# A change to a kernel

A Trainium2 kernel in Tile for eight cores. Each change is traced through the code before it is run; then its result is given, and at the end why.

## The inputs

From the reference program:

~~~python
kernel_name = 'mk_adaln_d1_jaxref_r8_9bf67d'
~~~

The reference program's inputs, by name, type and shape, before any split over the cores:

~~~text
L0_attn_x: bfloat16 [4, 256, 256]
L0_attn_Wq: bfloat16 [256, 256]
L0_attn_bq: bfloat16 [256]
L0_attn_Wk: bfloat16 [256, 256]
L0_attn_bk: bfloat16 [256]
L0_attn_Wv: bfloat16 [256, 256]
L0_attn_bv: bfloat16 [256]
L0_attn_Wo: bfloat16 [256, 256]
L0_attn_bo: bfloat16 [256]
L0_ffn_gate_kernel: bfloat16 [256, 8]
L0_ffn_w0_kernel: bfloat16 [8, 256, 512]
L0_ffn_w1_kernel: bfloat16 [8, 256, 512]
L0_ffn_wo_kernel: bfloat16 [8, 512, 256]
L0_c: bfloat16 [4, 256]
L0_wmod: bfloat16 [256, 1536]
~~~

## The kernel

This version passes the check below.

~~~python
import concourse.bass as bass
from concourse import mybir
from concourse.libnrt import (
    PhysicalAddress,
    get_dma_mask_from_physical,
    logical_to_physical_core_id,
)
AF = mybir.ActivationFunctionType
ALU = mybir.AluOpType
AX = mybir.AxisListType
ET = mybir.EngineType
BF = mybir.dt.bfloat16
F32 = mybir.dt.float32
N_EXPERTS = 8
BANK = 2048
def input_shard_spec():
    batch = ("core_a", "core_b")
    return {"L0_attn_x": (batch, None, None), "L0_c": (batch, None)}
def kernel(tc, ins, outs):
    nc = tc.nc
    with (
        tc.sbuf_pool(name="sb", bufs=1) as sb,
        tc.psum_pool(name="ps", bufs=1) as ps,
        nc.allow_non_contiguous_dma(reason="bias and condition columns"),
        nc.allow_low_precision(reason="bf16 operands"),
    ):
        every = sb.tile([128, 8, 256], BF, name="every")
        with tc.manual_schedule(engines={ET.PE, ET.DVE, ET.Activation, ET.SP, ET.Pool}):
            mine, spid = compute(tc, nc, sb, ps, ins, outs)
        gather(tc, nc, every, mine, spid, outs[0])
def gather(tc, nc, every, mine, spid, out):
    with tc.collective(replica_groups=[list(range(8))], shared_outs=[every[:]], sems=1) as cc:
        (recv,) = cc.sems
        for arm in tc.SwitchCoreId([ET.Pool], n=256):
            rank = arm.logical % 8
            me = int(arm) % 128
            core = lambda r: logical_to_physical_core_id(arm.logical - rank + r, arm.node_id_4, trn_type="TRN2")
            if rank == 0:
                cc.wait_entry_barrier(synchronizes=[])
                total = sum(bin(get_dma_mask_from_physical(core(r), me)).count("1") for r in range(1, 8))
                cc.wait_inc(recv, total, acquire=[every[:]])
            else:
                pa = PhysicalAddress.from_phys(core(0))
                cc.remote_dma(
                    every[:, rank, :], mine[:], remote_sem=recv, pid=pa.pnc, routing_id=pa.rid,
                    dma_engine_mask=get_dma_mask_from_physical(me, core(0)),
                )
    o_view = out.rearrange("b (h p) d -> p (b h) d", p=128)
    nc.scalar.dma_start(out=o_view[:, 0, :], in_=mine[:])
    nc.sync.dma_start(out=o_view[:, 1:8, :], in_=every[:, 1:8, :], cond=spid == 0)
def rsqrt(dve, pool, out, var, tmp, mhalf):
    dve.tensor_scalar_add(tmp, var, 1e-5)
    pool.tensor_tensor(out, tmp, mhalf, op=ALU.pow)
def compute(tc, nc, sb, ps, ins, outs):
    pe, dve, act, pool = nc.tensor, nc.vector, nc.scalar, nc.gpsimd
    def bank(name, shape, b, dtype=F32):
        return ps.tile(shape, dtype, name=name, offset=b * BANK)
    def tile(name, shape, dtype=BF):
        return sb.tile(shape, dtype, name=name)
    x, c, wmod = ins["L0_attn_x"], ins["L0_c"], ins["L0_wmod"]
    x_sb = tile("x_sb", [128, 2, 256])
    nc.sync.dma_start(out=x_sb[:], in_=x[0].rearrange("(t p) d -> p t d", p=128))
    cT = tile("cT", [128, 2])
    act.dma_start(out=cT[:], in_=c[0].rearrange("(k p) -> p k", p=128))
    wm = tile("wm", [128, 2, 1536])
    wm_src = wmod.rearrange("(k p) n -> p k n", p=128)
    def load_mod(lo, hi):
        nc.sync.dma_start(out=wm[:, :, lo:hi], in_=wm_src[:, :, lo:hi])
    def load_w(name):
        t = tile("w" + name, [128, 2, 256])
        nc.sync.dma_start(out=t[:], in_=ins["L0_attn_W" + name].rearrange("(k p) n -> p k n", p=128))
        return t
    bpad = tile("bpad", [1, 2, 16, 32])
    brow = tile("brow", [1, 2, 256])
    def load_bpad(i, name):
        nc.sync.dma_start(out=bpad[:, i, :, 0:16], in_=ins["L0_attn_b" + name].rearrange("(h j) -> h j", j=16).unsqueeze(0))
    def load_b(i, name):
        nc.sync.dma_start(out=brow[:, i, :], in_=ins["L0_attn_b" + name][:].unsqueeze(0))
    warm = tile("warm", [128, 512])
    dve.memset(warm[:], 0.0)
    wq_pad = tile("wq_pad", [128, 2, 16, 32])
    wk_pad = tile("wk_pad", [128, 2, 16, 32])
    mpad = tile("mpad", [128, 4, 2, 4, 32])
    v_sb = tile("v_sb", [128, 2, 16, 17])
    one = tile("one", [1, 128])
    dve.memset(bpad[:, :, :, 16:32], 0.0)
    dve.memset(bpad[:, 1, :, 16:17], 1.0)
    dve.memset(one[:], 1.0)
    dve.memset(wk_pad[:], 0.0)
    dve.memset(wq_pad[:], 0.0)
    mhalf = tile("mhalf", [128, 2], F32)
    onef = tile("onef", [128, 1], F32)
    pool.memset(mhalf[:], -0.5)
    pool.memset(onef[:], 1.0)
    eps = tile("eps", [128, 1], F32)
    pool.memset(eps[:], 1e-5)
    ident = tile("ident", [128, 128])
    pool.memset(ident[:], 1.0)
    pool.affine_select(
        out=ident[:], in_=ident[:], compare_op=ALU.is_equal, fill=0.0, base=0,
        pattern=[[-1, 128]], channel_multiplier=1,
    )
    pool.memset(mpad[:], 0.0)
    pool.memset(v_sb[:, :, :, 16:17], 1.0)
    ppid = pe.partition_id()
    load_mod(0, 512)
    wk = load_w("k")
    wq = load_w("q")
    load_bpad(1, "k")
    load_bpad(0, "q")
    wv = load_w("v")
    load_mod(512, 1536)
    wo = load_w("o")
    load_b(0, "v")
    load_b(1, "o")
    gate = tile("gate", [128, 2, 8])
    nc.sync.dma_start(out=gate[:], in_=ins["L0_ffn_gate_kernel"].rearrange("(k p) n -> p k n", p=128))
    w0s, w1s, wos = ([tile(f"{n}_{e}", [128, k, m]) for e in range(N_EXPERTS)] for n, k, m in (("w0", 2, 512), ("w1", 2, 512), ("wo", 4, 256)))
    def load_e(n, t, e):
        nc.sync.dma_start(out=t[e][:], in_=ins[f"L0_ffn_{n}_kernel"][e].rearrange("(k p) n -> p k n", p=128))
    for e in range(N_EXPERTS):
        load_e("w0", w0s, e)
        load_e("w1", w1s, e)
        if e < 4:
            load_e("wo", wos, e)
        if e > 0 and e < 5:
            load_e("wo", wos, 3 + e)
    spid = nc.sync.partition_id()
    def warm_up(b, n, cols=512):
        w_ps = bank(f"warm_ps{b}", [128, 512], b)
        for _ in range(n):
            pe.matmul(w_ps[:, 0:cols], warm[:, 0:128], warm[:, 0:cols], start=True, stop=True)
    warm_up(7, 5)
    cth = tile("cth", [128, 2], F32)
    sc = tile("sc", [128, 2])
    act.activation(cth[:], cT[:], AF.Tanh, scale=0.5)
    st1 = tile("st1", [128, 2, 6], F32)
    mv1 = tile("mv1", [128, 2, 2], F32)
    ve1 = tile("ve1", [128, 2], F32)
    rs1 = tile("rs1", [128, 2], F32)
    dve.bn_stats(st1[:, 0, :], x_sb[:, 0, :])
    dve.bn_stats(st1[:, 1, :], x_sb[:, 1, :])
    dve.bn_aggr(mv1[:, 0, :], st1[:, 0, :])
    dve.bn_aggr(mv1[:, 1, :], st1[:, 1, :])
    dve.scalar_tensor_tensor(sc[:], cth[:], 1.0, cT[:], op0=ALU.add, op1=ALU.mult)
    rsqrt(dve, pool, rs1[:], mv1[:, :, 1], ve1[:], mhalf[:])
    xc = tile("xc", [128, 2, 256])
    dg = tile("dg", [128, 2, 128])
    dve.tensor_scalar(xc[:, 0, :], x_sb[:, 0, :], mv1[:, 0, 0:1], None, op0=ALU.subtract)
    dve.tensor_scalar(xc[:, 1, :], x_sb[:, 1, :], mv1[:, 1, 0:1], None, op0=ALU.subtract)
    for t in range(2):
        dve.tensor_scalar(dg[:, t, :], ident[:], rs1[:, t : t + 1], None, op0=ALU.mult)
    sc_bc = tile("sc_bc", [128, 2, 128])
    pool.tensor_copy(sc_bc[:], sc[:].unsqueeze(2).broadcast_to([128, 2, 128]))
    modT_ps = bank("modT_ps", [128, 8], 0)
    def mod_cols(dst, j0, j1):
        for j in range(j0, j1):
            for k in range(2):
                pe.matmul(dst[:, j - j0 : j - j0 + 1], wm[:, k, j * 128 : j * 128 + 128], sc[:, k : k + 1], start=k == 0, stop=k == 1)
    mod_cols(modT_ps, 0, 4)
    modT = tile("modT", [128, 8], F32)
    act.mul(modT[:, 0:2], modT_ps[:, 0:2], 0.5)
    act.activation(modT[:, 2:4], modT_ps[:, 2:4], AF.Identity, scale=0.5, bias=onef[:])
    dve.tensor_copy(wk_pad[:, :, :, 0:16], wk[:].rearrange("p k (h j) -> p k h j", j=16))
    dve.tensor_copy(wq_pad[:, :, :, 0:16], wq[:].rearrange("p k (h j) -> p k h j", j=16))
    warm_up(7, 1)
    warm_up(7, 1, 128)
    hT = tile("hT", [128, 2, 256])
    hT_ps = [bank(f"hT_ps{k}", [128, 256], 2 + k) for k in range(2)]
    for t in range(2):
        for k in (1, 0):
            pe.matmul(hT_ps[k][:, t * 128 : t * 128 + 128], xc[:, t, k * 128 : k * 128 + 128], dg[:, t, :], start=True, stop=True)
    act.activation(hT[:, 1, :], hT_ps[1][:], AF.Identity, scale=modT[:, 3:4], bias=modT[:, 1:2])
    dve.tensor_scalar(hT[:, 0, :], hT_ps[0][:], modT[:, 2:3], modT[:, 0:1], op0=ALU.mult, op1=ALU.add)
    own = bass.ds((ppid % 2) * 128, 128)
    q_ps = bank("q_ps", [128, 4, 128], 1)
    k_ps = [bank(f"k_ps{ch}", [128, 256], 4 + ch) for ch in range(4)]
    q_sb = tile("q_sb", [128, 4, 128])
    k_sb = tile("k_sb", [128, 4, 256])
    def head_cols(w, k, ch):
        return w[:, k, ch * 4 : ch * 4 + 4, :].rearrange("p h j -> p (h j)")
    def bias_row(b, ch):
        return bpad[:, b, ch * 4 : ch * 4 + 4, :].rearrange("o h j -> o (h j)")
    kb = tile("kb", [128, 4], F32)
    for ch in range(4):
        pe.matmul(modT_ps[:, 4 + ch : 5 + ch], bias_row(1, ch), one[:, 0:1], start=True, stop=True)
    dve.tensor_copy(kb[:], modT_ps[:, 4:8])
    pe.matmul(q_ps[:], warm[:, 0:128], warm[:], start=True, stop=False, skip_group_check=True)
    for ch in range(4):
        pe.matmul(q_ps[:, ch, :], bias_row(0, ch), one[:, 0:128], start=False, stop=False, skip_group_check=True)
    graw = tile("graw", [128, 2, 256], F32)
    gs = tile("gs", [128, 2, 256], F32)
    gt = tile("gt", [128, 2, 256], F32)
    g = tile("g", [128, 2, 256], F32)
    wo_ga = tile("wo_ga", [128, 2, 256])
    bo_ga = tile("bo_ga", [1, 256])
    def gate_cols(g_ps, j):
        for k in range(2):
            pe.matmul(g_ps, sc_bc[:, k, :], wm[:, k, j * 256 : j * 256 + 256], start=k == 0, stop=k == 1)
    def clamp(i, parts):
        if 0 in parts:
            pool.tensor_scalar(gs[:, i, :], graw[:, i, :], 0.0, 0.5, op0=ALU.is_ge, op1=ALU.subtract)
            pool.tensor_mul(gt[:, i, :], graw[:, i, :], gs[:, i, :])
        if 1 in parts:
            pool.tensor_scalar(gt[:, i, :], gt[:, i, :], 0.125, 4.0, op0=ALU.max, op1=ALU.mult)
        if 2 in parts:
            pool.tensor_mul(g[:, i, :], gt[:, i, :], gs[:, i, :])
    def q_proj(ch):
        for k in (1, 0):
            pe.matmul(q_ps[:, ch, :], head_cols(wq_pad, k, ch), hT[:, k, own], start=False, stop=k == 0, skip_group_check=True)
    def k_proj(ch):
        for k in (1, 0):
            pe.matmul(k_ps[ch][:], head_cols(wk_pad, k, ch), hT[:, k, :], start=k == 1, stop=k == 0)
    def k_copy(ch):
        if ch % 2 == 0:
            dve.tensor_scalar_add(k_sb[:, ch, :], k_ps[ch][:], kb[:, ch : ch + 1])
        else:
            act.activation(k_sb[:, ch, :], k_ps[ch][:], AF.Identity, bias=kb[:, ch : ch + 1])
    k_proj(0)
    k_proj(1)
    for ch in range(4):
        q_proj(ch)
    k_proj(2)
    k_proj(3)
    k_copy(0)
    k_copy(1)
    dve.tensor_copy(q_sb[:, 0:2, :], q_ps[:, 0:2, :])
    act.copy(q_sb[:, 2:4, :], q_ps[:, 2:4, :])
    k_copy(2)
    k_copy(3)
    s_ps = [bank(f"s_ps{i}", [128, 2, 2, 256], 2 * i) for i in range(4)]
    def scores(hf):
        for ch in range(4):
            for gr in (2, 3, 0, 1):
                r = slice(32 * gr, 32 * gr + 32)
                p = slice(64 * (ch % 2), 64 * (ch % 2) + 64)
                pe.matmul(
                    s_ps[2 * hf + gr // 2][p, gr % 2, ch // 2, :], q_sb[r, ch, 64 * hf : 64 * hf + 64], k_sb[r, ch, :],
                    start=True, stop=True,
                )
    scores(0)
    g_ps = bank("g_ps", [128, 2, 256], 4)
    gate_cols(g_ps[:, 0, :], 2)
    gate_cols(g_ps[:, 1, :], 5)
    act.mul(graw[:], g_ps[:], 0.5)
    clamp(0, (0,))
    v_ps = bank("v_ps", [128, 2, 256], 5)
    for t in range(2):
        for k in range(2):
            pe.matmul(v_ps[:, t, :], hT[:, k, t * 128 : t * 128 + 128], wv[:, k, :], start=k == 0, stop=k == 1)
    act.copy(v_sb[:, :, :, 0:16], v_ps[:].rearrange("p t (h j) -> p t h j", j=16))
    m2_ps = bank("m2_ps", [128, 6], 6)
    mod_cols(m2_ps[:, 0:4], 6, 10)
    for k in range(2):
        pe.matmul(m2_ps[:, 4 + k : 5 + k], brow[:, 0, k * 128 : k * 128 + 128], one[:, 0:1], start=True, stop=True)
    warm_up(7, 1)
    bvc = tile("bvc", [128, 2], F32)
    act.mul(modT[:, 4:6], m2_ps[:, 0:2], 0.5)
    act.activation(modT[:, 6:8], m2_ps[:, 2:4], AF.Identity, scale=0.5, bias=onef[:])
    act.copy(bvc[:], m2_ps[:, 4:6])
    rows = [slice(0, 64), slice(64, 128)]
    qm = tile("qm", [128, 2, 4, 64])
    pT = tile("pT", [128, 4, 2, 4, 2, 64])
    att = tile("att", [128, 256])
    attT = tile("attT", [128, 2, 128])
    rsum = tile("rsum", [128, 2, 4, 2], F32)
    def row_max(i):
        s = i % 2
        m_out = mpad[:, i, :, 2 * s : 2 * s + 2, 16].rearrange("p u g -> p g u")
        dve.tensor_reduce(m_out, s_ps[i][:], axis=AX.X, op=ALU.max, negate=True)
    def shift(i):
        hf, s = i // 2, i % 2
        m_ps = bank(f"m_ps{i}", [128, 4, 64], 2 * i)
        pe.matmul(m_ps[:], ident[:], q_sb[:, :, rows[hf]], start=True, stop=False, skip_group_check=True)
        for u in range(2):
            pe.matmul(
                m_ps[:, 2 * u : 2 * u + 2, :].rearrange("p j q -> p (j q)"), mpad[:, i, u].rearrange("p h j -> p (h j)"), ident[:],
                start=False, stop=True, skip_group_check=True,
            )
        (dve.tensor_copy if i == 3 else act.copy)(qm[rows[s], hf], m_ps[rows[s]])
    def shifted(i):
        hf, s = i // 2, i % 2
        st = bank(f"st_ps{i}", [128, 2, 4, 2, 64], 2 * i)
        for ch in range(4):
            for kc in range(2):
                for gg in range(2):
                    r = slice(64 * s + 32 * gg, 64 * s + 32 * gg + 32)
                    pe.matmul(st[:, gg, ch, kc, :], k_sb[r, ch, kc * 128 : kc * 128 + 128], qm[r, hf, ch, :], start=True, stop=True)
        return st
    def probs(i, st):
        act.activation(pT[:, i], st[:], AF.Exp, scale=1.0 / 16.0)
    o_ps = {}
    def weighted(i):
        hf, s = i // 2, i % 2
        o_ps[i] = bank(f"o_ps{i}", [128, 4, 2, 17], 2 * i)
        for ch in range(4):
            for gg in range(2):
                h = 4 * ch + 2 * s + gg
                for kc in range(2):
                    pe.matmul(o_ps[i][rows[hf], ch, gg, :], pT[:, i, gg, ch, kc, :], v_sb[:, kc, h, :], start=kc == 0, stop=kc == 1)
    def normalize(i):
        hf, s = i // 2, i % 2
        r = rows[hf]
        dve.reciprocal(rsum[r, s], o_ps[i][r, :, :, 16])
        a = att[r, :].rearrange("p (c s g d) -> p c s g d", c=4, s=2, g=2)[:, :, s]
        dve.tensor_mul(a, o_ps[i][r, :, :, 0:16], rsum[r, s].unsqueeze(3).broadcast_to([64, 4, 2, 16]))
    x1 = {}
    def x1_start(hf):
        x1[hf] = bank(f"x1_{hf}", [128, 256], 1 - hf)
        x_own = x_sb[:, bass.ds(ppid % 2, 1), :].rearrange("p o d -> p (o d)")
        pe.matmul(x1[hf][:], ident[:], x_own, start=True, stop=False, skip_group_check=True)
    def att_transpose(hf):
        r = rows[hf]
        t_ps = bank(f"t_ps{hf}", [128, 2, 64], 3 + 2 * hf, BF)
        for k in range(2):
            pe.transpose(t_ps[:, k, :], att[r, k * 128 : k * 128 + 128], ident[r, r])
        dve.tensor_tensor(attT[:, :, r], t_ps[:], bvc[:].unsqueeze(2).broadcast_to([128, 2, 64]), op=ALU.add)
    def x1_finish(hf):
        r = rows[hf]
        pe.matmul(x1[hf][r, :], one[:, 0:64], bo_ga[:], start=False, stop=False, skip_group_check=True)
        for k in range(2):
            pe.matmul(x1[hf][r, :], attT[:, k, r], wo_ga[:, k, :], start=False, stop=k == 1, skip_group_check=True)
    st2 = tile("st2", [128, 6], F32)
    mv2 = tile("mv2", [128, 2], F32)
    ve2 = tile("ve2", [128, 1], F32)
    rs2 = tile("rs2", [128, 1], F32)
    xc2 = tile("xc2", [128, 256])
    dg2 = tile("dg2", [128, 64])
    h2T = tile("h2T", [128, 2, 128])
    x1_sb = tile("x1_sb", [128, 256], F32)
    def stats(hf):
        r = rows[hf]
        dve.bn_stats(st2[r], x1[hf][r])
        dve.bn_aggr(mv2[r], st2[r])
        rsqrt(dve, pool, rs2[r], mv2[r, 1:2], ve2[r], mhalf[r, 0:1])
    def center(hf):
        r = rows[hf]
        dve.tensor_scalar(xc2[r], x1[hf][r], mv2[r, 0:1], None, op0=ALU.subtract)
    def diag(hf):
        r = rows[hf]
        dve.tensor_scalar(dg2[r], ident[r, r], rs2[r], None, op0=ALU.mult)
    def h2_transpose(hf):
        r = rows[hf]
        h2_ps = bank(f"h2_ps{hf}", [128, 2, 64], 3 - 2 * hf)
        for k in (1, 0):
            pe.matmul(h2_ps[:, k, :], xc2[r, k * 128 : k * 128 + 128], dg2[r], start=True, stop=True)
        act.activation(h2T[:, 1, r], h2_ps[:, 1, :], AF.Identity, scale=modT[:, 7:8], bias=modT[:, 5:6])
        dve.tensor_scalar(h2T[:, 0, r], h2_ps[:, 0, :], modT[:, 6:7], modT[:, 4:5], op0=ALU.mult, op1=ALU.add)
    N_SPLIT = 4
    h_banks = ((4, 5), (6, 7), (2, 3))
    its = [tile(f"it_{e}", [128, 4, 128]) for e in range(N_EXPERTS)]
    jobs = []
    def hidden(e, r=slice(0, 128)):
        n = r.stop - r.start
        b0, b1 = h_banks[len(jobs) % 3]
        h0 = bank(f"h0_{len(jobs)}", [128, 4, n], b0)
        h1 = bank(f"h1_{len(jobs)}", [128, 4, n], b1)
        jobs.append((e, r, n, h0, h1, len(jobs)))
        for h, ws in ((h0, w0s), (h1, w1s)):
            for m in range(4):
                for k in range(2):
                    pe.matmul(h[:, m, :], ws[e][:, k, m * 128 : m * 128 + 128], h2T[:, k, r], start=k == 0, stop=k == 1)
    def gated(j):
        e, r, n, h0, h1, _ = jobs[j]
        s0 = tile(f"s0_{j}", [128, 4, n])
        act.activation(s0[:], h0[:], AF.Silu)
        dve.tensor_mul(its[e][:, :, r], s0[:], h1[:])
    acc = tile("acc", [128, 256], F32)
    cw = tile("cw", [128, 8], F32)
    mine = tile("mine", [128, 256])
    w2g = {}
    def combine(e):
        y = bank(f"y_{e}", [128, 256], 4 if e == N_EXPERTS - 1 else e % 2)
        w2 = w2g.get(e, wos[e])
        for m in range(4):
            pe.matmul(y[:], its[e][:, m, :], w2[:, m, :], start=m == 0, stop=m == 3)
        if e == 0:
            dve.tensor_scalar_mul(acc[:], y[:], cw[:, 0:1])
        else:
            dst = mine if e == N_EXPERTS - 1 else acc
            dve.scalar_tensor_tensor(dst[:], y[:], cw[:, e : e + 1], acc[:], op0=ALU.mult, op1=ALU.add)
    iota8 = tile("iota8", [128, 8], F32)
    lg = tile("lg", [128, 8], F32)
    top = tile("top", [128, 8], F32)
    idx = tile("idx", [128, 8], mybir.dt.uint32)
    idf = tile("idf", [128, 2], F32)
    dl = tile("dl", [128, 1], F32)
    th = tile("th", [128, 1], F32)
    w12 = tile("w12", [128, 2], F32)
    cw2 = tile("cw2", [128, 8], F32)
    junk = tile("junk", [128, 1], F32)
    row_max(0)
    row_max(1)
    shift(0)
    scores(1)
    row_max(2)
    row_max(3)
    clamp(0, (1, 2))
    st0 = shifted(0)
    act.activation(pT[:, 0, 0], st0[:, 0], AF.Exp, scale=1.0 / 16.0)
    shift(1)
    act.activation(pT[:, 0, 1], st0[:, 1], AF.Exp, scale=1.0 / 16.0)
    pool.tensor_mul(wo_ga[:], wo[:], g[:, 0, :].unsqueeze(1).broadcast_to([128, 2, 256]))
    pool.tensor_mul(bo_ga[:], brow[:, 1, :], g[0:1, 0, :])
    shift(2)
    probs(1, shifted(1))
    weighted(0)
    normalize(0)
    probs(2, shifted(2))
    shift(3)
    warm_up(1, 1)
    weighted(1)
    probs(3, shifted(3))
    act.activation(junk[:], onef[:], AF.Silu)
    normalize(1)
    x1_start(0)
    weighted(2)
    att_transpose(0)
    normalize(2)
    x1_finish(0)
    stats(0)
    warm_up(3, 1)
    weighted(3)
    x1_start(1)
    normalize(3)
    center(0)
    att_transpose(1)
    x1_finish(1)
    act.copy(x1_sb[rows[0]], x1[0][rows[0]])
    diag(0)
    h2_transpose(0)
    clamp(1, (0,))
    stats(1)
    center(1)
    hidden(0, rows[0])
    gated(0)
    diag(1)
    hidden(1, rows[0])
    gated(1)
    hidden(2, rows[0])
    h2_transpose(1)
    act.copy(x1_sb[rows[1]], x1[1][rows[1]])
    clamp(1, (1, 2))
    gb = g[:, 1, :]
    for e in range(N_EXPERTS - 3, N_EXPERTS):
        w2g[e] = tile(f"w2g_{e}", [128, 4, 256])
        pool.tensor_mul(w2g[e][:], wos[e][:], gb.unsqueeze(1).broadcast_to([128, 4, 256]))
    for e in range(8):
        dve.memset(iota8[:, e : e + 1], float(e))
    gated(2)
    hidden(3, rows[0])
    hidden(0, rows[1])
    l_ps = bank("l_ps", [128, 8], 1)
    for k in range(2):
        pe.matmul(l_ps[:], h2T[:, k, :], gate[:, k, :], start=k == 0, stop=k == 1)
    gated(3)
    dve.tensor_copy(lg[:], l_ps[:])
    dve.max(top[:], lg[:])
    dve.tensor_sub(dl[:], top[:, 0:1], top[:, 1:2])
    dve.max_index(idx[:], top[:], lg[:])
    gated(4)
    act.activation(th[:], dl[:], AF.Tanh, scale=0.5)
    hidden(1, rows[1])
    dve.tensor_copy(idf[:], idx[:, 0:2])
    dve.tensor_scalar(w12[:, 0:1], th[:], 0.5, 0.5, op0=ALU.mult, op1=ALU.add)
    dve.tensor_scalar(w12[:, 1:2], th[:], -0.5, 0.5, op0=ALU.mult, op1=ALU.add)
    gated(5)
    dve.tensor_scalar(cw[:], iota8[:], idf[:, 0:1], w12[:, 0:1], op0=ALU.is_equal, op1=ALU.mult)
    dve.tensor_scalar(cw2[:], iota8[:], idf[:, 1:2], w12[:, 1:2], op0=ALU.is_equal, op1=ALU.mult)
    dve.tensor_add(cw[:], cw[:], cw2[:])
    combine(0)
    for e in (2, 3):
        hidden(e, rows[1])
        gated(e + 4)
        combine(e - 1)
    for e in range(4, N_EXPERTS):
        hidden(e)
        gated(e + 4)
        combine(e - 1)
        if e == N_EXPERTS - 3:
            dve.tensor_mul(acc[:], acc[:], gb)
            dve.tensor_add(acc[:], acc[:], x1_sb[:])
    combine(N_EXPERTS - 1)
    return mine, spid
~~~

## The check

Each version is built for the chip and then run in the instruction-level simulator with its race detector on. The run must end, and the outputs must be finite and agree with the reference within bounds. A version can fail by a data race, a semaphore race, a deadlock, NaN or inf, wrong values, a read of memory that it has not written, or a refusal by the build. The simulator fills memory that was never written with NaN and refuses most reads of bytes that still belong to an earlier tile. Tile gives a tile its slot at its first write; tiles of one tag take their slots in the order in which the code first writes them, while other ready work may be reordered; a deadlock over slots is found when the kernel is built.

## Change 1, to the kernel above

~~~diff
--- before.py
+++ after.py
@@ -216,18 +216,13 @@
             dve.tensor_scalar_add(k_sb[:, ch, :], k_ps[ch][:], kb[:, ch : ch + 1])
         else:
             act.activation(k_sb[:, ch, :], k_ps[ch][:], AF.Identity, bias=kb[:, ch : ch + 1])
-    k_proj(0)
-    k_proj(1)
     for ch in range(4):
         q_proj(ch)
-    k_proj(2)
-    k_proj(3)
-    k_copy(0)
-    k_copy(1)
-    dve.tensor_copy(q_sb[:, 0:2, :], q_ps[:, 0:2, :])
-    act.copy(q_sb[:, 2:4, :], q_ps[:, 2:4, :])
-    k_copy(2)
-    k_copy(3)
+    for ch in range(4):
+        k_proj(ch)
+    act.copy(q_sb[:], q_ps[:])
+    for ch in range(4):
+        k_copy(ch)
     s_ps = [bank(f"s_ps{i}", [128, 2, 2, 256], 2 * i) for i in range(4)]
     def scores(hf):
         for ch in range(4):
@@ -253,7 +248,6 @@
     mod_cols(m2_ps[:, 0:4], 6, 10)
     for k in range(2):
         pe.matmul(m2_ps[:, 4 + k : 5 + k], brow[:, 0, k * 128 : k * 128 + 128], one[:, 0:1], start=True, stop=True)
-    warm_up(7, 1)
     bvc = tile("bvc", [128, 2], F32)
     act.mul(modT[:, 4:6], m2_ps[:, 0:2], 0.5)
     act.activation(modT[:, 6:8], m2_ps[:, 2:4], AF.Identity, scale=0.5, bias=onef[:])
@@ -317,13 +311,14 @@
         dve.tensor_tensor(attT[:, :, r], t_ps[:], bvc[:].unsqueeze(2).broadcast_to([128, 2, 64]), op=ALU.add)
     def x1_finish(hf):
         r = rows[hf]
-        pe.matmul(x1[hf][r, :], one[:, 0:64], bo_ga[:], start=False, stop=False, skip_group_check=True)
         for k in range(2):
-            pe.matmul(x1[hf][r, :], attT[:, k, r], wo_ga[:, k, :], start=False, stop=k == 1, skip_group_check=True)
+            pe.matmul(x1[hf][r, :], attT[:, k, r], wo_ga[:, k, :], start=False, stop=False, skip_group_check=True)
+        pe.matmul(x1[hf][r, :], one[:, 0:64], bo_ga[:], start=False, stop=True, skip_group_check=True)
     st2 = tile("st2", [128, 6], F32)
     mv2 = tile("mv2", [128, 2], F32)
     ve2 = tile("ve2", [128, 1], F32)
     rs2 = tile("rs2", [128, 1], F32)
+    nm2 = tile("nm2", [128, 1], F32)
     xc2 = tile("xc2", [128, 256])
     dg2 = tile("dg2", [128, 64])
     h2T = tile("h2T", [128, 2, 128])
@@ -332,10 +327,15 @@
         r = rows[hf]
         dve.bn_stats(st2[r], x1[hf][r])
         dve.bn_aggr(mv2[r], st2[r])
+        if hf == 0:
+            pool.tensor_scalar_mul(nm2[r], mv2[r, 0:1], -1.0)
         rsqrt(dve, pool, rs2[r], mv2[r, 1:2], ve2[r], mhalf[r, 0:1])
     def center(hf):
         r = rows[hf]
-        dve.tensor_scalar(xc2[r], x1[hf][r], mv2[r, 0:1], None, op0=ALU.subtract)
+        if hf == 0:
+            act.activation(xc2[r], x1[hf][r], AF.Identity, bias=nm2[r])
+        else:
+            dve.tensor_scalar(xc2[r], x1[hf][r], mv2[r, 0:1], None, op0=ALU.subtract)
     def diag(hf):
         r = rows[hf]
         dve.tensor_scalar(dg2[r], ident[r, r], rs2[r], None, op0=ALU.mult)
@@ -408,37 +408,37 @@
     normalize(0)
     probs(2, shifted(2))
     shift(3)
-    warm_up(1, 1)
+    x1_start(0)
     weighted(1)
     probs(3, shifted(3))
-    act.activation(junk[:], onef[:], AF.Silu)
     normalize(1)
-    x1_start(0)
-    weighted(2)
+    warm_up(0, 1)
     att_transpose(0)
-    normalize(2)
     x1_finish(0)
     stats(0)
-    warm_up(3, 1)
+    weighted(2)
+    normalize(2)
+    warm_up(0, 1)
+    x1_start(1)
     weighted(3)
-    x1_start(1)
     normalize(3)
     center(0)
+    diag(0)
     att_transpose(1)
+    h2_transpose(0)
+    act.activation(junk[:], onef[:], AF.Silu)
+    clamp(1, (0,))
     x1_finish(1)
-    act.copy(x1_sb[rows[0]], x1[0][rows[0]])
-    diag(0)
-    h2_transpose(0)
-    clamp(1, (0,))
     stats(1)
     center(1)
     hidden(0, rows[0])
     gated(0)
     diag(1)
     hidden(1, rows[0])
-    gated(1)
     hidden(2, rows[0])
     h2_transpose(1)
+    gated(1)
+    act.copy(x1_sb[rows[0]], x1[0][rows[0]])
     act.copy(x1_sb[rows[1]], x1[1][rows[1]])
     clamp(1, (1, 2))
     gb = g[:, 1, :]
~~~

### Trace

1. Hunks in diff order.
 - Projections: the order becomes all `q_proj`, then all `k_proj`, one `act.copy(q_sb[:], q_ps[:])`, then the `k_copy` calls. This touches bank 1 (q_ps), banks 4 to 7 (k_ps), q_sb and k_sb.
 - One `warm_up(7, 1)` after m2_ps is removed (bank 7).
 - `x1_finish`: the bias matmul goes last and carries `stop=True`.
 - New tile `nm2` [128,1] F32, written by Pool in `stats(0)`. `center(0)` moves to ScalarE with `bias=nm2[r]`.
 - Main order: `x1_start(0)` comes before `weighted(1)`. The warm-ups move to bank 0. `weighted(2)`, `normalize(2)`, `diag(0)`, `h2_transpose(0)`, the Silu on junk and `gated(1)` move. `act.copy(x1_sb[rows[0]], x1[0][rows[0]])` moves from before `h2_transpose(0)` to after `h2_transpose(1)` and `gated(1)`.

2. Projections. `q_ps` was opened with start=True over the whole of bank 1, then given bias rows with start=False. `q_proj` adds to it with start=False. Does any `k_proj` touch bank 1? They use banks 4 to 7, so no bits of bank 1 are cleared. `q_sb` [128,4,128] is copied whole before `scores(0)` reads it. The `k_copy` calls write all four `k_sb` slices before `scores(0)`. The source `q_ps` is 512 F32, one bank, and ScalarE may read PSUM. The values are unchanged.

3. Removed `warm_up(7, 1)`. It wrote only a scratch tile that nothing reads. Bank 7 then goes from k_ps3 to s_ps3. k_ps3's last reader is `k_copy(3)`, issued on ScalarE well before `scores(1)`. No value depends on the removed block.

4. `x1_finish`. The group in bank 1 (hf 0) or bank 0 (hf 1) starts with `x1_start`, `start=True`, on all 128 rows. The three later adds commute up to rounding, and the Trainium skill's PSUM page states that the last-matmul flag has no observable effect. `bo_ga` is written by Pool before. Harmless.

5. `nm2`. Pool runs `pool.tensor_scalar_mul(nm2[r], mv2[r, 0:1], -1.0)` with r = 0:64, SBUF to SBUF, so Pool has no PSUM operand. The reader `act.activation(xc2[r], x1[hf][r], AF.Identity, bias=nm2[r])` uses the same 64 rows with hf 0 only. x + (-mean) equals the old subtraction. Rows 64:128 of nm2 are never written and never read.

6. `x1_start(0)` earlier, bank 1. The previous holder is st_ps0 (4096 bytes, banks 0 and 1). Its readers are the two Exp activations into `pT[:, 0, 0]` and `pT[:, 0, 1]`, both ahead on ScalarE. Can PE waiting there close a cycle? The second Exp is preceded on ScalarE by the qm copy of `shift(1)`, whose matmuls PE issued earlier. No cycle here.

7. `warm_up(0, 1)` twice, bank 0. Before it stands o_ps0, last read by `normalize(0)` on VectorE; after it comes x1_1 by `x1_start(1)`. No access to o_ps0 follows. `weighted(2)` takes bank 4 after `probs(2)` has read st_ps2, and `weighted(3)` takes bank 6 after `probs(3)`. Each holder's readers come earlier in the code.

8. First half. `att_transpose(0)`: t_ps0 in bank 3, after st_ps1 (banks 2 and 3) has been read by `probs(1)`. att rows 0:64 are complete after normalize 0 and 1. `h2_transpose(0)`: bank 3 - 0 = 3, after t_ps0 was read by the VectorE add. xc2 and dg2 rows 0:64 are written by `center(0)` and `diag(0)` before. `hidden(0)` takes banks 4 and 5 (o_ps2 and t_ps1 already read), `hidden(1)` 6 and 7, `hidden(2)` 2 and 3 (o_ps1 and h2_ps0 read). All of these close.

9. `h2_transpose(1)`. `h2_ps = bank(f"h2_ps{hf}", [128, 2, 64], 3 - 2 * hf)` gives bank 1 for hf = 1, bytes 2048 to 2560 of each partition. `x1[hf] = bank(f"x1_{hf}", [128, 256], 1 - hf)` gives bank 1 for hf = 0, bytes 2048 to 3072. So h2_ps1 takes the bytes of x1_0. Are all accesses of x1_0 over by then? `bn_stats` in `stats(0)` and `center(0)` are. The third reader is now below:
 `h2_transpose(1)`, `gated(1)`, `act.copy(x1_sb[rows[0]], x1[0][rows[0]])`.
 In the earlier version that copy stood before `h2_transpose(0)`, so bank 1 was free.

10. Following the wait. h2_ps1 can have its bytes only after x1_0 is released, and a release depends on every accessor of the tile, the late copy included. So the first PE matmul of `h2_transpose(1)` waits for that `act.copy`. The engines are in a manual schedule, so ScalarE keeps code order:
 - `act.activation(h2T[:, 1, r], h2_ps[:, 1, :], ...)` of `h2_transpose(1)`,
 - Silu of `gated(1)`,
 - `act.copy` of x1_0.
 The first of these needs the PE result in h2_ps1. The manual schedule keeps ScalarE in code order, so the copy cannot pass it. PE waits for ScalarE's copy, the copy stands behind the activation, and the activation waits for PE: a closed cycle, on every schedule.

11. Could it show as something else? If the bytes were handed over without counting the late reader, the copy would read h2_ps1's data under x1_0's name, a stale-tile read. The release rule over all accessors makes the slot wait the first thing met, and such a wait is found at build. `act.copy(x1_sb[rows[1]], x1[1][rows[1]])` reads bank 0, whose next holder is y_0 in `combine(0)`, later. That one is sound.

12. Weighing. The other hunks close. The moved x1_sb copy for rows 0:64 reads x1_0 after bank 1 has been claimed by h2_ps1, and the PE and ScalarE order around it forms a cycle. Forecast: a deadlock over the slot of bank 1, found when the kernel is built; a stale-tile read is the lesser alternative.

Verdict before the run: it deadlocks (chance of passing: 4 in 100).

### Result

The version deadlocked.

~~~text
concourse.bass_interp.DeadlockException: Deadlock detected!
Tile h2_ps1_678 (needed by I-679, InstMatmult from kernel.py::346) is waiting for a slot of tag 'offset=2048 bytes=2048 bufs=1 align_bytes=32' of pool 'ps' (bufs=1); all of that tag's slots are held by x1_0_503.
If the tiles on a line above must be live at the same time, raise bufs= for their tag or give some of them another tag.
If tiles on the same bytes must be live at the same time, give one of them other bytes, for example with offset= or a larger ring window.
Core 0, ins I-680, InstMatmult from kernel.py::346 deadlocked waiting for instruction I-679, InstMatmult from kernel.py::346 to start in instruction I-680
Core 0, ins I-681, InstActivation from kernel.py::347 deadlocked waiting for instruction I-680, InstMatmult from kernel.py::346 to complete in instruction I-681
Core 0, ins I-681, InstActivation from kernel.py::347 deadlocked waiting for instruction I-679, InstMatmult from kernel.py::346 to complete in instruction I-681
Core 0, ins I-682, InstTensorScalarPtr from kernel.py::348 deadlocked waiting for instruction I-680, InstMatmult from kernel.py::346 to complete in instruction I-682
Core 0, ins I-682, InstTensorScalarPtr from kernel.py::348 deadlocked waiting for instruction I-681, InstActivation from kernel.py::347 to complete in instruction I-682
Core 0, ins I-684, InstActivation from kernel.py::366 deadlocked waiting for instruction I-681, InstActivation from kernel.py::347 to start in instruction I-684
Core 0, ins I-685, InstTensorTensor from kernel.py::367 deadlocked waiting for instruction I-684, InstActivation from kernel.py::366 to complete in instruction I-685
Core 0, ins I-685, InstTensorTensor from kernel.py::367 deadlocked waiting for instruction I-682, InstTensorScalarPtr from kernel.py::348 to start in instruction I-685
Core 0, ins I-686, InstTensorCopy from kernel.py::441 deadlocked waiting for instruction I-684, InstActivation from kernel.py::366 to start in instruction I-686
[cut]
~~~

## Trying a fix

Steps 9 and 10 found it. The message's h2_ps1_678, needed by I-679, is their bank 1 claim (offset=2048), and x1_0_503 its holder; I-681 waits for I-679 and I-680, and I-684 stands behind I-681. The copy must precede `h2_transpose(1)` on ScalarE.

~~~diff
--- before.py
+++ after.py
@@ -437,7 +437,7 @@
     hidden(1, rows[0])
     hidden(2, rows[0])
+    act.copy(x1_sb[rows[0]], x1[0][rows[0]])
     h2_transpose(1)
     gated(1)
-    act.copy(x1_sb[rows[0]], x1[0][rows[0]])
     act.copy(x1_sb[rows[1]], x1[1][rows[1]])
     clamp(1, (1, 2))
~~~

The copy then needs only the finished x1_0 and stands behind `gated(0)`, whose matmuls precede `h2_transpose(1)` on PE, so the wait for bank 1 ends. No tile or byte is added. `gated(1)` keeps its place before `hidden(0, rows[1])` needs banks 6 and 7. The copy for rows 64:128 still precedes y_0 in bank 0. The remaining risk is a fault hidden by the build's stop; the other bank handovers recount cleanly. Chance of passing: 94 in 100.

The patched version passed the check.

The run confirms that nothing else in the change fails the check; the patched version was not run on a chip. The patch cures the fault by moving one line and keeps every other line of the change. It gives up only the copy's later place: the matmuls of `h2_transpose(1)` still wait for it, but it no longer waits for them. Any earlier place on ScalarE after `x1_finish(0)` avoids the cycle too.

## Why change 1 failed

A tile's bytes pass to the next tile only after every accessor of the old one, and ScalarE keeps code order in the manual schedule. The first rule comes from the trace's step 10 and shows in the message's slot wait; the second shows in its "to start" waits. Before the change, the copy of `x1_0` stood ahead of both `h2_transpose` calls, so no ScalarE work on `h2_ps1` preceded it.

On a chip. The build stops while the instructions are being ordered, so no program exists and nothing reaches a chip.

The trace in hindsight. The forecast of the trace was right. Steps 9 and 10 decided it, with the bank arithmetic and the ScalarE order.

Step 6 holds where it makes st_ps0 the previous holder of bank 1: [128, 2, 4, 2, 64] F32 is 1024 elements or 4096 bytes per partition, and `weighted(0)` then puts o_ps0 in bank 0 only.

The result settles step 11's doubt: the wait for the slot came first, not a stale-tile read. The patched version's pass agrees with step 12, which says that the other hunks close, though it tests them only together.

To carry over. When a reader of a PSUM tile is moved later in a manual schedule, compute the bytes of each tile first written between its old and new place. Where they overlap the bytes of the tile being read, check that nothing the reading engine must get through before the moved read waits for the new tile's first write, whether directly or through the order of another engine.
